# A change to a kernel

A Trainium2 kernel in raw Bass. Each change is traced through the code before it is run; then its result is given, and at the end why.

## The kernel

This version passes the check below. Parts that the changes do not touch are left out, as marked.

~~~python
from contextlib import ExitStack
import concourse.bass as bass
from concourse import mybir
P = 128
F32 = mybir.dt.float32
BF16 = mybir.dt.bfloat16
ALU = mybir.AluOpType
ACT = mybir.ActivationFunctionType
AX = mybir.AxisListType
LN_EPS = 1e-5
RMS_EPS = 1e-6
QUANT_EPS = 1e-6
N_HEADS = 4
EXP_LN = "natural_log_exp_and_others"
# ... lines 15 to 21 stand in the diff
    STATE = d["m0_Alog"].shape[2]
    HALVES = d["m0_Alog"].shape[0]
    FFN_H = d["gateT"].shape[1]
    FB = (FFN_H + P - 1) // P
    FFN_ROWS = [min(P, FFN_H - P * j) for j in range(FB)]
    MH = d["fcT"].shape[1] // P
    E = d["w1"].shape[0]
    MOE_H = d["w2"].shape[1]
    MB = MOE_H // P
    QB = T // P
# ... lines 32 to 37 stand in the diff
        def sb(name, shape, dt=F32):
            return ctx.enter_context(nc.sbuf_tensor(name, shape, dt))
        bank = ctx.enter_context(nc.psum_tensor("bank", [P, 8, T], F32))
        sems = {}
# ... lines 42 to 47 left out
        ident = sb("ident", [P, P])
        center = sb("center", [P, P])
        mean_d = sb("mean_d", [P, P])
        mean_h = sb("mean_h", [P, P])
# ... lines 52 to 59 stand in the diff
        one_col = sb("one_col", [P, 1])
        M = []
        for m in range(2):
            M.append(dict(
# ... lines 64 to 75 left out
        wgate = sb("wgate", [P, FFN_H])
        wup = sb("wup", [P, FFN_H])
        wdown = sb("wdown", [P, FB, D])
        fc = sb("fc", [P, MH * P])
        proj = sb("proj", [P, MH, D])
        lnw = sb("lnw", [P, MH])
        lnb = sb("lnb", [P, MH])
# ... lines 83 to 89 stand in the diff
        xl = sb("xl", [P, T])
        xn = [sb(f"xn{m}", [P, PAD + T]) for m in range(2)]
        rstd_m = sb("rstd_m", [P, T])
        xs = sb("xs", [P, HALVES, T])
# ... lines 94 to 98 left out
        delta = sb("delta", [P, HALVES, T])
        du = sb("du", [P, HALVES, T])
        yd = du
        dbu = sb("dbu", [P, 2, HALVES, T])
        hst = sb("hst", [P, 2, HALVES, T])
        sp_abs, sp_max = hst[:, 0], hst[:, 1]
        hc = sb("hc", [P, 4, HALVES, T])
        csb = sb("csb", [P, 2, T])
        winx = [hst[:, 0, 0, 0:HALVES * P], hst[:, 1, 0, 0:HALVES * P]]
        xkeep = sb("xkeep", [P, T])
        h0 = sb("h0", [P, T])
        nrm = sb("nrm", [P, T])
# ... lines 111 to 119 left out
        gs = sb("gs", [P, 4, T])
        gc = sb("gc", [P, 4, T])
        prob, probT = gs, gc
        x1 = sb("x1", [P, T])
# ... lines 124 to 142 stand in the diff
        MBANK, DBANK = 0, 6
        GROUPS, n = [], 0
        while n < STATE:
            size = 2 if n % PAIR_EVERY == 0 and n + 1 < STATE else 1
            GROUPS.append(tuple(range(n, n + size)))
            n += size
        GROUP_OF = [g for g, group in enumerate(GROUPS) for _ in group]
        PAIRS_UP_TO = [sum(len(x) == 2 for x in GROUPS[:g + 1]) for g in range(len(GROUPS))]
# ... lines 151 to 157 stand in the diff
                ("conv", 2), ("z", 2), ("xs", 2), ("zs", 2), ("proj", 1), ("dtrows", 1),
                ("hi", 1), ("rest", 1), ("mid", 1), ("midcopy", 1), ("lo", 1), ("dtp", 2),
                ("spabs", 2), ("spmax", 2), ("spexp", 1), ("spln", 1), ("delta", 1), ("du", 1),
# ... lines 161 to 166 left out
                ("attT", 1), ("o_mm", 1), ("h1", 1),
                ("gate_mm", FB), ("up_mm", FB), ("gs", FB), ("gu", FB), ("down_mm", 1),
# ... lines 169 to 182 stand in the diff
        def seq(t, k):
            return t[:, k, :] if isinstance(k, int) else t[:, bass.ds(k, 1), :].rearrange("p o t -> p (o t)")
        early, late = [], []
        early += [(dst[:], d[key]) for dst, key in ((center, "center"), (mean_d, "mean_d"), (norm_m, "norm_m"))]
        for m in range(2):
# ... lines 188 to 193 left out
            early.append((M[m]["wdt"][:], d[f"m{m}_dtT"]))
            early.append((M[m]["db"][:], d[f"m{m}_db"]))
            early.append((M[m]["A"][:], d[f"m{m}_Alog"].rearrange("h p n -> p h n")))
            early.append((M[m]["dskip"][:], d[f"m{m}_D"]))
# ... lines 198 to 210 stand in the diff
        @block.sync
        def _(sp):
            def load_x(k):
                sp.dma_start(xin[:], d["xT"][bass.ds(k, 1), :, :].rearrange("o p t -> (o p) t")) \
                    .then_inc(sems["x_loaded"], 16)
            load_x(0)
            for dst, src in early:
# ... lines 218 to 231 stand in the diff
                if step == 3:
                    pool.wait_ge(sems["ffn_res"], nth(k, "ffn_res"))
                    pool.tensor_tensor(x1[:], nrm[:], xkeep[:], ALU.add).then_inc(sems["x1"], 1)
            def mamba(c, side):
                for step in range(HEAD):
                    side(step)
                for n in range(STATE):
# ... lines 239 to 243 left out
                    pool.tensor_tensor(hc[:, n % 4], hst[:, n % 2],
                                       csb[:, n % 2:n % 2 + 1, :].to_broadcast([P, HALVES, T]),
                                       ALU.mult).then_inc(sems["hc"], 1)
                    if len(GROUPS[GROUP_OF[n]]) == 2 and GROUPS[GROUP_OF[n]][1] == n:
                        pool.wait_ge(sems["hc"], nth(c, "hc", n + 1))
                        pool.tensor_tensor(hc[:, (n - 1) % 4], hc[:, (n - 1) % 4], hc[:, n % 4], ALU.add) \
                            .then_inc(sems["pair"], 1)
            mamba(0, lambda step: None)
            with pool.Fori(1, SEQS) as k:
                mamba(2 * k - 1, lambda step: ff_side(k - 1, step))
# ... lines 254 to 259 stand in the diff
            act.wait_ge(sems["early_loaded"], 16 * len(early))
            for m in range(2):
                act.activation(M[m]["A"][:], M[m]["A"][:], ACT.Exp).then_inc(sems["setup_act"], 1)
            act.wait_ge(sems["setup_dve"], 1)
            def inverse_root(norm, i, var_bank, eps, tile):
                act.wait_ge(sems[norm + "_var"], nth(i, norm + "_var"))
                act.activation(tile[:], bank[:, var_bank, :], ACT.Ln, bias=eps[:]).then_inc(sems[norm + "_logged"], 1)
                act.wait_ge(sems[norm + "_logged"], nth(i, norm + "_logged"))
                act.activation(tile[:], tile[:], ACT.Exp, scale=-0.5).then_inc(sems[norm + "_rstd"], 1)
            def head_norm(c, m, k):
                act.wait_ge(sems["ln_centered"], nth(c, "ln_centered"))
                act.activation(rstd_m[:], bank[:, 0, :], ACT.Square).then_inc(sems["ln_squared"], 1)
                inverse_root("ln", c, 1, eps_ln, rstd_m)
                if m == 0:
                    act.wait_ge(sems["ln_done"], nth(c, "ln_done"))
                    act.activation(rstd_m[:], xl[:], ACT.Square).then_inc(sems["rms_squared"], 1)
                    inverse_root("rms", k, 1, eps_rms, rstd_m)
            def head_silu(c, m, follows):
                for h in range(HALVES):
# ... lines 279 to 281 left out
                    act.activation(xs[:, h], bank[:, 2 + h, :], ACT.Silu, bias=M[m]["cb"][:, h:h + 1]) \
                        .then_inc(sems["xs"], 1)
# ... lines 284 to 289 left out
            def mamba(c, m, side, follower=None):
# ... lines 291 to 313 left out
                act.wait_ge(sems["delta"], nth(c, "delta"))
                act.wait_ge(sems["spmax"], nth(c, "spmax", 2))
                for n in range(STATE):
                    for h in range(HALVES):
                        if n >= 1:
                            act.wait_ge(sems["scan"], nth(c, "scan", 2 * n - 1 + h))
                        act.activation(bank[:, 2 + h, :], delta[:, h], ACT.Exp,
                                       scale=w["A"][:, h, n:n + 1]).then_inc(sems["dA"], 1)
                    act.wait_ge(sems["cbc"], nth(c, "cbc", n + 1))
                    if n >= 2:
                        act.wait_ge(sems["hc"], nth(c, "hc", n - 1))
# ... lines 325 to 329 left out
            def attention_side(k, step):
                if step == 0:
                    act.wait_ge(sems["res"], nth(side_res(k), "res"))
                    act.activation(rstd_d[:], h0[:], ACT.Square).then_inc(sems["dn_squared"], 1)
                    act.activation(xkeep[:], xin[:], ACT.Copy).then_inc(sems["xkeep"], 1)
# ... lines 335 to 343 left out
                if 0 <= i < TILES:
# ... lines 345 to 349 left out
                    act.activation(prob[:, i % 2, 0:keys], bank[:, DBANK + i % 2, 0:keys], ACT.Exp,
                                   bias=nmax[:, i:i + 1], accum_out=psums[:, j, h:h + 1]) \
# ... lines 352 to 369 left out
            def ff_side(k, step):
# ... lines 371 to 378 left out
                            .then_inc(sems["gs"], 1)
# ... lines 380 to 385 left out
                if step == 8:
                    for j in range(MH):
                        act.wait_ge(sems["fc_mm"], nth(k, "fc_mm", j + 1))
                        act.activation(gs[:, j], bank[:, DBANK + j % 2, :], ACT.Gelu).then_inc(sems["gelu"], 1)
                    act.preload_act_table_set(EXP_LN)
                if step == 12:
                    act.wait_ge(sems["gcen"], nth(k, "gcen"))
                    act.activation(gs[:], gc[:], ACT.Square).then_inc(sems["dn_squared"], 1)
# ... lines 394 to 410 left out
            slot_pair(SEQS - 1, True)
            for step in range(SIDE_STEPS):
                ff_side(SEQS - 1, step)
# ... lines 414 to 439 stand in the diff
            dve.memset(eps_rms[:], RMS_EPS)
            dve.memset(ones[:], 1.0)
# ... lines 442 to 445 left out
            for m in range(2):
# ... lines 447 to 449 left out
                dve.tensor_tensor(w["cw"][:], w["cw"][:], winx[m].unsqueeze(1).to_broadcast([P, TAPS, HALVES * P]),
                                  ALU.mult).then_inc(sems["folded"], 1)
            def ternary_weights():
                dve.wait_ge(sems["late_loaded"], 16 * len(late))
                last = [1]
                def step_done(ins):
                    ins.then_inc(sems["setup_dve"], 1)
                    last[0] += 1
                    dve.wait_ge(sems["setup_dve"], last[0])
# ... lines 459 to 475 left out
                dve.wait_ge(sems["ln_rstd"], nth(c, "ln_rstd"))
                dve.tensor_tensor(xl[:] if m == 0 else xn[1][:, PAD:], bank[:, 0, :], rstd_m[:], ALU.mult) \
                    .then_inc(sems["ln_done"], 1)
# ... lines 479 to 483 left out
            def mamba(c, m, k, side, follower=None):
# ... lines 485 to 503 left out
                dve.tensor_tensor(delta[:], sp_max, sp_abs, ALU.add).then_inc(sems["delta"], 1)
                dve.wait_ge(sems["delta"], nth(c, "delta"))
                dve.tensor_tensor(du[:], delta[:], xs[:], ALU.mult).then_inc(sems["du"], 1)
                side(4)
                side(5)
                dve.wait_ge(sems["du"], nth(c, "du"))
# ... lines 510 to 522 left out
                        dve.wait_ge(sems["hc"], nth(c, "hc", n - 1))
# ... lines 524 to 539 left out
                dst, res = (h0[:], xl[:]) if m == 0 else (seq(x3, k), x2[:])
                dve.tensor_tensor(dst, bank[:, 1, :], res, ALU.add).then_inc(sems["res"], 1)
# ... lines 542 to 565 left out
            def ff_side(k, step):
# ... lines 567 to 572 left out
                        dve.wait_ge(sems["gs"], nth(k, "gs", j + 1))
# ... lines 574 to 582 left out
                if step == 11:
                    dve.wait_ge(sems["gmean"], nth(k, "gmean"))
                    dve.tensor_tensor(gc[:], gs[:], bank[:, DBANK:DBANK + 1, :].to_broadcast([P, MH, T]),
                                      ALU.subtract).then_inc(sems["gcen"], 1)
                if step == 15:
                    dve.wait_ge(sems["pj_mm"], nth(k, "pj_mm"))
                    dve.wait_ge(sems["dn_rstd"], nth(4 * k + 3, "dn_rstd"))
                    dve.tensor_tensor(h1[:], bank[:, DBANK, :], rstd_d[:], ALU.mult).then_inc(sems["pj_scaled"], 1)
# ... lines 591 to 605 left out
            with dve.Fori(1, SEQS - 1) as k:
                slot_pair(k, False)
            slot_pair(SEQS - 1, True)
            for step in range(SIDE_STEPS):
# ... lines 610 to 656 stand in the diff
                return pe.matmul(dst, lhsT, rhs, start=start, stop=stop)
            def ternary_weights():
                pe.wait_ge(sems["setup_dve"], 3)
                pe.wait_ge(sems["res"], 1)
                mm(bank[:, 0, 0:2], ones[:], absr[:]).then_inc(sems["setup_pe"], 1)
                pe.wait_ge(sems["setup_dve"], SETUP_DONE[0] - 1)
                for j in range(MH):
                    last = mm(bank[:, 0, 2:3], proj[:, j, :], lnb[:, j:j + 1], j == 0, j == MH - 1)
                last.then_inc(sems["setup_pe"], 1)
                pe.wait_ge(sems["setup_dve"], SETUP_DONE[0])
            def variance(norm, i, dst_bank, tile):
                pe.wait_ge(sems[norm + "_squared"], nth(i, norm + "_squared"))
                mm(bank[:, dst_bank, :], mean_d[:], tile[:]).then_inc(sems[norm + "_var"], 1)
            def head_norm(c, m, k):
                if m == 0:
                    pe.wait_ge(sems["x_loaded"], nth(k, "x_loaded", 16))
                else:
                    pe.wait_ge(sems["x2"], nth(k, "x2"))
                mm(bank[:, 0, :], center[:], (xin if m == 0 else x2)[:]).then_inc(sems["ln_centered"], 1)
                variance("ln", c, 1, rstd_m)
            def head_conv(c, m, k, follows):
# ... lines 678 to 681 left out
                    pe.wait_ge(sems["ln_done"], nth(c, "ln_done"))
                for h in range(HALVES):
                    for tap in range(TAPS):
                        last = mm(bank[:, 2 + h, :], M[m]["cw"][:, tap, P * h:P * h + P], xn[m][:, tap:tap + T],
# ... lines 686 to 691 left out
            def mamba(c, m, k, side, late_side, follower=None):
# ... lines 693 to 698 left out
                for h in range(HALVES):
                    pe.wait_ge(sems["xs"], nth(c, "xs", h + 1))
                    last = mm(bank[0:rows, 0, :], w["wx"][:, h, :], xs[:, h], h == 0, h == HALVES - 1)
# ... lines 702 to 721 left out
                def accumulate(g):
                    first = GROUPS[g][0]
                    if len(GROUPS[g]) == 2:
                        pe.wait_ge(sems["pair"], nth(c, "pair", PAIRS_UP_TO[g]))
                    else:
                        pe.wait_ge(sems["hc"], nth(c, "hc", first + 1))
                    for h in range(HALVES):
                        last = mm(bank[:, 4 + h, :], ident[:], hc[:, first % 4, h], g == 0, g == len(GROUPS) - 1)
# ... lines 730 to 774 left out
            def attention_late(k, step):
# ... lines 776 to 794 left out
                if step == SIDE_STEPS - 1:
                    pe.wait_ge(sems["att"], nth(k, "att"))
                    for j in range(QB):
                        last = pe.transpose(bank[:, DBANK, P * j:P * j + P], att[:, j, :], ident[:])
# ... lines 799 to 801 left out
            def ff_side(k, step):
# ... lines 803 to 808 left out
                            pe.wait_ge(sems["gs"], nth(k, "gs", j - 1))
# ... lines 810 to 814 left out
                            pe.wait_ge(sems["gs"], nth(k, "gs", j + 2))
# ... lines 816 to 819 left out
                if step == 3:
                    for j, rows in enumerate(FFN_ROWS):
                        pe.wait_ge(sems["gu"], nth(k, "gu", max(j + 1, 2)))
                        last = mm(bank[:, DBANK, :], wdown[0:rows, j, :], gc[0:rows, j], j == 0, j == FB - 1)
# ... lines 824 to 837 left out
                if step == 10:
                    pe.wait_ge(sems["gelu"], nth(k, "gelu", MH))
                    for j in range(MH):
                        last = mm(bank[:, DBANK, :], mean_h[:], gs[:, j], j == 0, j == MH - 1)
                    last.then_inc(sems["gmean"], 1)
                if step == 13:
                    pe.wait_ge(sems["dn_squared"], nth(4 * k + 3, "dn_squared"))
                    for j in range(MH):
                        last = mm(bank[:, DBANK + 1, :], mean_h[:], gs[:, j], j == 0, j == MH - 1)
                    last.then_inc(sems["dn_var"], 1)
                if step == 14:
                    for j in range(MH):
                        last = mm(bank[:, DBANK, :], projw[:, j, :], gc[:, j], j == 0, j == MH - 1)
                    last.then_inc(sems["pj_mm"], 1)
# ... lines 852 to 870 left out
            for step in range(SIDE_STEPS):
                ff_side(SEQS - 1, step)
            pe.wait_ge(sems["res"], nth(2 * SEQS - 2, "res"))
            head_norm(2 * SEQS - 1, 1, SEQS - 1)
# ... lines 875 to 914 stand in the diff
    from concourse import mybir
    from concourse.bass_utils import run_bass_kernel_spmd
    a = {k: np.asarray(v) for k, v in a.items()}
    x = a["L0_attn_x"]
    SEQS, T, D = x.shape
    f32 = np.float32
    half_cols = lambda v: v.reshape(2, 128).T
    STATE, E, QB, BCR = 16, 8, T // 128, 32
    xp = a["L0_attn_x_proj_w"]
    eye = np.eye(128, dtype=f32)
    pick = np.zeros((3 * BCR, BCR, 128), f32)
# ... lines 926 to 934 stand in the diff
    put = {
        "xT": x.transpose(0, 2, 1),
# ... lines 937 to 944 stand in the diff
        "m0_cb": half_cols(a["L0_attn_conv_b"]), "m0_wx": xp.T, "m0_dtT": a["L0_attn_dt_w"].T,
        "m0_db": half_cols(a["L0_attn_dt_b"]), "m0_Alog": a["L0_attn_A_log"].reshape(2, 128, STATE),
# ... lines 947 to 959 left out
    for name in ("pick", "ident16", "causal"):
        put[name] = put[name].astype(ml_dtypes.bfloat16)
    nc = bacc.Bacc("TRN2", target_bir_lowering=False, num_devices=1)
    arrays, dram = {}, {}
    for name, v in put.items():
# ... lines 965 to 971 stand in the diff
~~~

## The check

Each version is built for the chip and then run in the instruction-level simulator with its race detector on. The run must end, and the outputs must be finite and agree with the reference within bounds. A version can fail by a data race, a semaphore race, a deadlock, NaN or inf, wrong values, a read of memory that it has not written, or a refusal by the build. The simulator fills memory that was never written with NaN and refuses most reads of bytes that still belong to an earlier tile. The race detector takes semaphore waits and drains, with what follows from them, as order. Queue order serves between TensorE's matmuls and transposes, except in the row-tile case below; on another engine it does not order a compute instruction's write after an earlier compute instruction's read, whatever the distance. It also counts as data races, when nothing orders them, two engines on one PSUM bank and 32-partition quadrant, reads included; two matmuls from different row tiles of one tiling mode into one bank and quadrant; and two Pool instructions in which different Q7 cores both read or both write the same 16 partitions, the cores being counted from each operand's start partition. A wait on an engine's compute instruction covers its earlier compute instructions. Most reads of SBUF or PSUM bytes last written under another tensor's name are refused, padding included.

## Change 1, to the kernel above

~~~diff
--- before.py
+++ after.py
@@ -15,7 +15,7 @@
 PAIR_EVERY = 3
 PER = {}
 SETUP_DONE = []
-def build(nc, d, out):
+def build(nc, d, sorted_rows, out):
     SEQS, D, T = d["xT"].shape
     TAPS = d["m0_cw"].shape[0]
     PAD = TAPS - 1
@@ -32,6 +32,10 @@
     HD = D // N_HEADS
     SCALE = float(HD) ** -0.5
     BCR = 2 * STATE
+    G = SEQS * QB
+    NT = d["blank"].shape[0] // P
+    ROW = d["blank"].shape[1]
+    MEAN, RSTD, PROB, TOKEN = D, D + 1, D + 2, D + 3
     DTR = {0: 1, 1: d["m1_dtT"].shape[0]}
     assert D == P and T == 512 and HALVES == 2
     with ExitStack() as ctx:
@@ -52,8 +56,12 @@
         ones = sb("ones", [P, P])
         causal = sb("causal", [P, P], BF16)
         pick = sb("pick", [3 * BCR, BCR, P], BF16)
-        eminus = sb("eminus", [P, QB, E])
-        rowpick = sb("rowpick", [E, E, P])
+        eminus = sb("eminus", [P, E])
+        token_id = sb("token_id", [P, G])
+        earlier = sb("earlier", [P, P])
+        new_expert = sb("new_expert", [P, E, G])
+        tile_starts = sb("tile_starts", [P, G])
+        tile_id = sb("tile_id", [P, NT])
         ident16 = sb("ident16", [P, P], BF16)
         eps_ln = sb("eps_ln", [P, 1])
         eps_rms = sb("eps_rms", [P, 1])
@@ -83,7 +91,7 @@
         projw = sb("projw", [P, MH, D])
         projb = sb("projb", [P, 1])
         router = sb("router", [P, E])
-        router_b = sb("router_b", [1, E])
+        router_b = sb("router_b", [P, E])
         w1 = sb("w1", [P, E, 2 * MOE_H])
         w2 = sb("w2", [P, E, MB, D])
         xin = sb("xin", [P, T])
@@ -124,19 +132,34 @@
         att = x1[:].rearrange("p (j n) -> p j n", j=QB)
         x2 = sb("x2", [P, T])
         x3 = sb("x3", [P, SEQS, T])
-        n3 = nrm
-        lg = sb("lg", [P, QB, E])
-        lmax = sb("lmax", [P, QB])
-        le = sb("le", [P, QB, E])
-        lsum = sb("lsum", [P, QB])
-        lprob = sb("lprob", [P, QB])
-        eqm = sb("eqm", [P, QB, E])
-        cand = sb("cand", [P, QB, E])
-        first = sb("first", [P, QB])
-        onehot = sb("onehot", [P, QB, E])
-        gate = sb("gate", [P, QB, E])
-        gateT = sb("gateT", [E, T])
-        gbc, es, eg, ey = hst[:, 0], hst[:, 1], delta, du
+        router_c = sb("router_c", [P, E])
+        stats = sb("stats", [P, G, 6])
+        meanvar = sb("meanvar", [P, G, 2])
+        lg = sb("lg", [P, G, E])
+        lmax = sb("lmax", [P, G])
+        le = sb("le", [P, G, E])
+        lsum = sb("lsum", [P, G])
+        cand = sb("cand", [P, G, E])
+        first = sb("first", [P, G])
+        onehot = sb("onehot", [P, E, G])
+        upto = sb("upto", [P, E, G])
+        place = sb("place", [P, E, G])
+        starts = sb("starts", [P, E, G])
+        tiles_of = sb("tiles_of", [P, E])
+        tiles_upto = sb("tiles_upto", [P, E])
+        tiles_before = sb("tiles_before", [P, E])
+        row_f = sb("row_f", [P, G])
+        row_of = sb("row_of", [P, G], mybir.dt.uint32)
+        past = sb("past", [P, NT, E])
+        expert_f = sb("expert_f", [P, NT])
+        expert_of = sb("expert_of", [P, NT], mybir.dt.int32)
+        target = sb("target", [P, 2], mybir.dt.uint32)
+        trows = hc[:].rearrange("p a h t -> p (a h t)")[:, 0:G * ROW].rearrange("p (g w) -> p g w", w=ROW)
+        srows = hc[:].rearrange("p a h t -> p (a h t)")[:, 0:NT * ROW].rearrange("p (g w) -> p g w", w=ROW)
+        nrow = gs[:, 0, 0:2 * D].rearrange("p (s n) -> p s n", s=2)
+        xT = gs[:, 1, 0:2 * P].rearrange("p (s n) -> p s n", s=2)
+        orow = gs[:, 2, 0:2 * D].rearrange("p (s n) -> p s n", s=2)
+        es, ey, eyT = delta, du, xs
         absr = sb("absr", [P, 2])
         thr = sb("thr", [P, 4])
         qtmp, qtmp2 = x1, x2
@@ -151,7 +174,7 @@
         TILES = N_HEADS * QB
         for name, per in (
                 ("early_loaded", 0), ("late_loaded", 0), ("folded", 0), ("setup_dve", 0), ("setup_act", 0), ("setup_pe", 0),
-                ("x_loaded", 16), ("out_stored", 16), ("xkeep", 1), ("outs_ready", 1),
+                ("x_loaded", 16), ("out_stored", 16), ("xkeep", 1),
                 ("ln_centered", 1), ("ln_squared", 1), ("ln_var", 1), ("ln_logged", 1), ("ln_rstd", 1), ("ln_done", 1),
                 ("rms_squared", 1), ("rms_var", 1), ("rms_logged", 1), ("rms_rstd", 1), ("rms_done", 1),
                 ("dn_squared", 1), ("dn_var", 1), ("dn_logged", 1), ("dn_rstd", 1), ("dn_done", 1), ("dn_centered", 1),
@@ -169,14 +192,18 @@
                 ("ffn_res", 1), ("x1", 1),
                 ("fc_mm", MH), ("gelu", MH), ("gmean", 1), ("gcen", 1), ("pj_mm", 1), ("pj_scaled", 1),
                 ("x2", 1),
-                ("logit_mm", 1), ("lmax", 1), ("lsub", 1), ("lexp", 1), ("lsum", 1), ("lprob", 1),
-                ("eqm", 1), ("cand", 1), ("first", 1), ("onehot", 1), ("gate", 1), ("gateT_mm", 1),
-                ("gateT", 1), ("gbc_mm", E), ("gbc", E), ("ea_mm", E * MB), ("eg_mm", E * MB),
-                ("es", E * MB), ("eg", E * MB), ("ey", E * MB), ("ew2", E * MB)):
+("router_mm", 1), ("router_c", 1), ("xrow_mm", SEQS), ("xrow", SEQS), ("logit_mm", 1), ("stats", G),
+                ("meanvar", G), ("mlog", 1), ("rstd", 1), ("lscaled", 1), ("lbiased", 1), ("lmax", 1), ("lsub", 1),
+                ("lexp", 1), ("lsum", 1), ("eqm", 1), ("cand", 1), ("first", 1), ("onehot", 1), ("count_mm", 1),
+                ("route", 0), ("rows_made", 0), ("row_of", 1), ("experts", 1), ("scattered", 16), ("blanked", 16),
+                ("srows_first", 16), ("srows_rest", 16),
+                ("nrow", 1), ("xT_mm", 1), ("xT", 1), ("ea_mm", 1), ("eg_mm", 1), ("es", 1), ("ey", 1),
+                ("eyT_mm", 1), ("eyT", 1), ("down_e", 1), ("target", 1), ("orow", 1)):
             PER[name] = per
             sems[name] = ctx.enter_context(nc.semaphore(name))
         def nth(i, name, k=1):
             return i * PER[name] + k
+        FIRST_TILES = 4
         HEAD = 6
         SIDE_STEPS = HEAD + STATE
         TILE0 = 3
@@ -198,13 +225,15 @@
             early.append((M[m]["wo"][:], d[f"m{m}_wo"].rearrange("(h p) n -> p h n", p=P)))
         early += [(pick[:], d["pick"]), (ident[:], d["ident"])]
         late += [(dst[:], d[key]) for dst, key in (
-            (mean_h, "mean_h"), (causal, "causal"), (ident16, "ident16"), (eminus, "eminus"), (rowpick, "rowpick"),
+            (mean_h, "mean_h"), (causal, "causal"), (ident16, "ident16"), (eminus, "eminus"), (token_id, "token_id"),
+            (earlier, "earlier"), (new_expert, "new_expert"), (tile_starts, "tile_starts"), (tile_id, "tile_id"),
             (norm_a, "norm_a"), (norm_f, "norm_f"), (wq, "qT"), (wk, "kT"), (wv, "vT"), (wo, "oT"),
-            (wgate, "gateT"), (wup, "upT"), (fc, "fcT"), (router, "router"), (router_b, "router_b"),
+            (wgate, "gateT"), (wup, "upT"), (fc, "fcT"), (router, "router"),
             (lnw, "lnw"), (lnb, "lnb"))]
         for j, rows in enumerate(FFN_ROWS):
             late.append((wdown[0:rows, j, :], d["downT"][P * j:P * j + rows, :]))
         late.append((proj[:], d["projT"].rearrange("(j p) n -> p j n", p=P)))
+        late.append((router_b[:], d["router_b"].to_broadcast([P, E])))
         late.append((w1[:], d["w1"].rearrange("e p n -> p e n")))
         late.append((w2[:], d["w2"].rearrange("e (j p) n -> p e j n", p=P)))
         block = ctx.enter_context(nc.Block())
@@ -218,14 +247,14 @@
                 sp.dma_start(dst, src).then_inc(sems["early_loaded"], 16)
             for dst, src in late:
                 sp.dma_start(dst, src).then_inc(sems["late_loaded"], 16)
+            sp.dma_start(sorted_rows, d["blank"]).then_inc(sems["blanked"], 16)
             with sp.Fori(1, SEQS) as k:
                 sp.wait_ge(sems["xkeep"], nth(k - 1, "xkeep"))
                 load_x(k)
-            with sp.Fori(0, SEQS) as b:
-                sp.wait_ge(sems["outs_ready"], nth(b, "outs_ready"))
-                sp.dma_start(out[bass.ds(b, 1), :, :].rearrange("o p t -> (o p) t"), seq(x3, b)) \
-                    .then_inc(sems["out_stored"], 16)
-            sp.wait_ge(sems["out_stored"], 16 * SEQS)
+            sp.wait_ge(sems["scattered"], nth(0, "scattered", 16 * G))
+            by_tile = sorted_rows.rearrange("(i p) w -> p i w", p=P)
+            sp.dma_start(srows[:, 0:FIRST_TILES, :], by_tile[:, 0:FIRST_TILES, :]).then_inc(sems["srows_first"], 16)
+            sp.dma_start(srows[:, FIRST_TILES:, :], by_tile[:, FIRST_TILES:, :]).then_inc(sems["srows_rest"], 16)
         @block.gpsimd
         def _(pool):
             def ff_side(k, step):
@@ -254,6 +283,20 @@
                 mamba(2 * k, lambda step: None)
             ff_side(SEQS - 1, 3)
             mamba(2 * SEQS - 1, lambda step: None)
+            pool.wait_ge(sems["blanked"], 16)
+            pool.wait_ge(sems["rows_made"], 5)
+            pool.wait_ge(sems["row_of"], 1)
+            for g in range(G):
+                pool.indirect_dma_start(sorted_rows, bass.IndirectOffsetOnAxis(row_of[:, g:g + 1], 0),
+                                        trows[:, g, :], None).then_inc(sems["scattered"], 16)
+            with pool.Fori(0, NT // 2) as pair:
+                for s in range(2):
+                    pool.wait_ge(sems["orow"], nth(2 * pair + s, "orow"))
+                    pool.wait_ge(sems["target"], nth(2 * pair + s, "target"))
+                    pool.wait_ge(sems["row_of"], 1)
+                    pool.indirect_dma_start(out, bass.IndirectOffsetOnAxis(target[:, s:s + 1], 0),
+                                            orow[:, s, :], None).then_inc(sems["out_stored"], 16)
+            pool.wait_ge(sems["out_stored"], 16 * NT)
         @block.scalar
         def _(act):
             act.preload_act_table_set(EXP_LN)
@@ -414,26 +457,50 @@
             head_norm(2 * SEQS - 1, 1, SEQS - 1)
             head_silu(2 * SEQS - 1, 1, True)
             mamba(2 * SEQS - 1, 1, lambda step: None)
-            with act.Fori(0, SEQS) as b:
-                act.preload_act_table_set(EXP_LN)
-                act.wait_ge(sems["ln_centered"], nth(b + 2 * SEQS, "ln_centered"))
-                act.activation(rstd_m[:], bank[:, 0, :], ACT.Square).then_inc(sems["ln_squared"], 1)
-                inverse_root("ln", b + 2 * SEQS, 1, eps_ln, rstd_m)
-                act.wait_ge(sems["lsub"], nth(b, "lsub"))
-                act.activation(le[:], lg[:], ACT.Exp).then_inc(sems["lexp"], 1)
-                act.wait_ge(sems["gateT_mm"], nth(b, "gateT_mm"))
-                act.activation(gateT[:], bank[0:E, 0, :], ACT.Copy).then_inc(sems["gateT"], 1)
-                for e in range(E):
-                    act.wait_ge(sems["gbc_mm"], nth(b, "gbc_mm", e + 1))
-                    if e >= 2:
-                        act.wait_ge(sems["ey"], nth(b, "ey", MB * (e - 1)))
-                    act.activation(gbc[:, e % 2], bank[:, 0, :], ACT.Copy).then_inc(sems["gbc"], 1)
-                    for j in range(MB):
-                        i = e * MB + j
-                        act.wait_ge(sems["ea_mm"], nth(b, "ea_mm", i + 1))
-                        if i >= 2:
-                            act.wait_ge(sems["eg"], nth(b, "eg", i - 1))
-                        act.activation(es[:, i % 2], bank[:, 2 + i % 2, :], ACT.Silu).then_inc(sems["es"], 1)
+            act.preload_act_table_set(EXP_LN)
+            act.wait_ge(sems["router_mm"], 1)
+            act.activation(router_c[:], bank[:, 4, 0:E], ACT.Copy).then_inc(sems["router_c"], 1)
+            act.wait_ge(sems["res"], nth(2 * SEQS - 1, "res"))
+            for b in range(SEQS):
+                act.wait_ge(sems["xrow_mm"], nth(0, "xrow_mm", b + 1))
+                act.activation(trows[:, QB * b:QB * b + QB, 0:D], bank[:, b, :].rearrange("p (j n) -> p j n", n=D),
+                               ACT.Copy).then_inc(sems["xrow"], 1)
+            act.wait_ge(sems["meanvar"], nth(0, "meanvar", G))
+            act.activation(trows[:, :, RSTD], meanvar[:, :, 1], ACT.Ln, bias=eps_ln[:]).then_inc(sems["mlog"], 1)
+            act.wait_ge(sems["mlog"], 1)
+            act.activation(trows[:, :, RSTD], trows[:, :, RSTD], ACT.Exp, scale=-0.5).then_inc(sems["rstd"], 1)
+            act.wait_ge(sems["lsub"], 1)
+            act.activation(le[:], lg[:], ACT.Exp).then_inc(sems["lexp"], 1)
+            def turned(i, s):
+                act.wait_ge(sems["xT_mm"], nth(i, "xT_mm"))
+                act.activation(xT[:, s], bank[:, 0, 0:P], ACT.Copy).then_inc(sems["xT"], 1)
+            def silu_of(i, s, reused):
+                act.wait_ge(sems["ea_mm"], nth(i, "ea_mm"))
+                if reused:
+                    act.wait_ge(sems["ey"], nth(i - 2, "ey"))
+                act.activation(es[:, s], bank[:, 1 + s, :], ACT.Silu).then_inc(sems["es"], 1)
+            def hidden_turned(i, s, reused):
+                act.wait_ge(sems["eyT_mm"], nth(i, "eyT_mm"))
+                if reused:
+                    act.wait_ge(sems["down_e"], nth(i - 2, "down_e"))
+                act.activation(eyT[:, s], bank[:, 5, :], ACT.Copy).then_inc(sems["eyT"], 1)
+            turned(0, 0)
+            for i in range(2):
+                silu_of(i, i, False)
+                turned(i + 1, 1 - i)
+                if i >= 1:
+                    hidden_turned(0, 0, False)
+            with act.Fori(1, NT // 2 - 1) as pair:
+                for s in range(2):
+                    silu_of(2 * pair + s, s, True)
+                    turned(2 * pair + s + 1, 1 - s)
+                    hidden_turned(2 * pair + s - 1, 1 - s, True)
+            for i in range(NT - 2, NT + 1):
+                if i < NT:
+                    silu_of(i, i % 2, True)
+                if i + 1 < NT:
+                    turned(i + 1, (i + 1) % 2)
+                hidden_turned(i - 1, (i - 1) % 2, True)
         @block.vector
         def _(dve):
             dve.memset(eps_ln[:], LN_EPS)
@@ -610,47 +677,114 @@
                 ff_side(SEQS - 1, step)
             head_ln(2 * SEQS - 1, 1)
             mamba(2 * SEQS - 1, 1, SEQS - 1, lambda step: None)
-            with dve.Fori(0, SEQS) as b:
-                dve.wait_ge(sems["ln_rstd"], nth(b + 2 * SEQS, "ln_rstd"))
-                dve.tensor_tensor(n3[:], bank[:, 0, :], rstd_m[:], ALU.mult).then_inc(sems["ln_done"], 1)
-                dve.wait_ge(sems["logit_mm"], nth(b, "logit_mm"))
-                logits = bank[:, 2, 0:QB * E].rearrange("p (j e) -> p j e", e=E)
-                dve.tensor_reduce(lmax[:], logits, AX.X, ALU.max).then_inc(sems["lmax"], 1)
-                dve.wait_ge(sems["lmax"], nth(b, "lmax"))
-                dve.tensor_tensor(lg[:], logits, lmax[:].unsqueeze(2).to_broadcast([P, QB, E]),
-                                  ALU.subtract).then_inc(sems["lsub"], 1)
-                dve.wait_ge(sems["lsub"], nth(b, "lsub"))
-                dve.tensor_scalar(eqm[:], lg[:], 0.0, None, ALU.is_ge).then_inc(sems["eqm"], 1)
-                dve.wait_ge(sems["eqm"], nth(b, "eqm"))
-                dve.tensor_tensor(cand[:], eqm[:], eminus[:], ALU.mult).then_inc(sems["cand"], 1)
-                dve.wait_ge(sems["cand"], nth(b, "cand"))
-                dve.tensor_reduce(first[:], cand[:], AX.X, ALU.min).then_inc(sems["first"], 1)
-                dve.wait_ge(sems["first"], nth(b, "first"))
-                dve.tensor_tensor(onehot[:], eminus[:], first[:].unsqueeze(2).to_broadcast([P, QB, E]),
-                                  ALU.is_equal).then_inc(sems["onehot"], 1)
-                dve.wait_ge(sems["lexp"], nth(b, "lexp"))
-                dve.tensor_reduce(lsum[:], le[:], AX.X, ALU.add).then_inc(sems["lsum"], 1)
-                dve.wait_ge(sems["lsum"], nth(b, "lsum"))
-                dve.reciprocal(lprob[:], lsum[:]).then_inc(sems["lprob"], 1)
-                dve.wait_ge(sems["lprob"], nth(b, "lprob"))
-                dve.wait_ge(sems["onehot"], nth(b, "onehot"))
-                dve.tensor_tensor(gate[:], onehot[:], lprob[:].unsqueeze(2).to_broadcast([P, QB, E]),
-                                  ALU.mult).then_inc(sems["gate"], 1)
-                for e in range(E):
-                    for j in range(MB):
-                        i = e * MB + j
-                        dve.wait_ge(sems["es"], nth(b, "es", i + 1))
-                        dve.wait_ge(sems["eg_mm"], nth(b, "eg_mm", i + 1))
-                        dve.tensor_tensor(eg[:, i % 2], es[:, i % 2], bank[:, 4 + i % 2, :], ALU.mult) \
-                            .then_inc(sems["eg"], 1)
-                        dve.wait_ge(sems["eg"], nth(b, "eg", i + 1))
-                        dve.wait_ge(sems["gbc"], nth(b, "gbc", e + 1))
-                        if i >= 2:
-                            dve.wait_ge(sems["ew2"], nth(b, "ew2", i - 1))
-                        dve.tensor_tensor(ey[:, i % 2], eg[:, i % 2], gbc[:, e % 2], ALU.mult) \
-                            .then_inc(sems["ey"], 1)
-                dve.wait_ge(sems["ew2"], nth(b, "ew2", E * MB))
-                dve.tensor_tensor(seq(x3, b), bank[:, 6, :], seq(x3, b), ALU.add).then_inc(sems["outs_ready"], 1)
+            for g in range(G):
+                if g % QB == 0:
+                    dve.wait_ge(sems["xrow"], nth(0, "xrow", g // QB + 1))
+                dve.bn_stats(stats[:, g, :], trows[:, g, 0:D]).then_inc(sems["stats"], 1)
+            for g in range(G):
+                dve.wait_ge(sems["stats"], nth(0, "stats", g + 1))
+                dve.bn_aggr(meanvar[:, g, :], stats[:, g, :]).then_inc(sems["meanvar"], 1)
+            dve.tensor_copy(trows[:, :, TOKEN], token_id[:]).then_inc(sems["rows_made"], 1)
+            dve.wait_ge(sems["meanvar"], nth(0, "meanvar", G))
+            dve.tensor_copy(trows[:, :, MEAN], meanvar[:, :, 0]).then_inc(sems["rows_made"], 1)
+            dve.wait_ge(sems["logit_mm"], 1)
+            dve.wait_ge(sems["rstd"], 1)
+            logits = bank[:, 4, 0:G * E].rearrange("p (g e) -> p g e", e=E)
+            dve.tensor_tensor(lg[:], logits, trows[:, :, RSTD:RSTD + 1].to_broadcast([P, G, E]), ALU.mult) \
+                .then_inc(sems["lscaled"], 1)
+            dve.wait_ge(sems["lscaled"], 1)
+            dve.tensor_tensor(lg[:], lg[:], router_b[:].unsqueeze(1).to_broadcast([P, G, E]), ALU.add) \
+                .then_inc(sems["lbiased"], 1)
+            dve.wait_ge(sems["lbiased"], 1)
+            dve.tensor_reduce(lmax[:], lg[:], AX.X, ALU.max).then_inc(sems["lmax"], 1)
+            dve.wait_ge(sems["lmax"], 1)
+            dve.tensor_tensor(lg[:], lg[:], lmax[:].unsqueeze(2).to_broadcast([P, G, E]),
+                              ALU.subtract).then_inc(sems["lsub"], 1)
+            dve.wait_ge(sems["lsub"], 1)
+            dve.scalar_tensor_tensor(cand[:], lg[:], 0.0, eminus[:].unsqueeze(1).to_broadcast([P, G, E]),
+                                     ALU.is_ge, ALU.mult).then_inc(sems["cand"], 1)
+            dve.wait_ge(sems["cand"], 1)
+            dve.tensor_reduce(first[:], cand[:], AX.X, ALU.min).then_inc(sems["first"], 1)
+            dve.wait_ge(sems["first"], 1)
+            dve.tensor_tensor(onehot[:], eminus[:].unsqueeze(2).to_broadcast([P, E, G]),
+                              first[:].unsqueeze(1).to_broadcast([P, E, G]), ALU.is_equal).then_inc(sems["onehot"], 1)
+            dve.wait_ge(sems["lexp"], 1)
+            dve.tensor_reduce(lsum[:], le[:], AX.X, ALU.add).then_inc(sems["lsum"], 1)
+            dve.wait_ge(sems["lsum"], 1)
+            dve.reciprocal(trows[:, :, PROB], lsum[:]).then_inc(sems["rows_made"], 1)
+            step = [0]
+            def routed(ins):
+                ins.then_inc(sems["route"], 1)
+                step[0] += 1
+                dve.wait_ge(sems["route"], step[0])
+            flat = lambda t: t[:].rearrange("p e g -> p (e g)")
+            ranks = bank[:, 5, 0:E * G].rearrange("p (e g) -> p e g", g=G)
+            totals = bank[:, 6, 0:E * G].rearrange("p (e g) -> p e g", g=G)
+            dve.wait_ge(sems["count_mm"], 1)
+            routed(dve.tensor_tensor_scan(flat(upto), flat(new_expert), bank[:, 6, 0:E * G], 0.0, ALU.mult, ALU.add))
+            dve.tensor_tensor(place[:], upto[:], totals, ALU.subtract).then_inc(sems["rows_made"], 1)
+            routed(dve.tensor_tensor(starts[:], upto[:, :, G - 1:G].to_broadcast([P, E, G]),
+                                     tile_starts[:].unsqueeze(1).to_broadcast([P, E, G]), ALU.is_gt))
+            dve.wait_ge(sems["rows_made"], 4)
+            dve.tensor_tensor(place[:], place[:], ranks, ALU.add).then_inc(sems["rows_made"], 1)
+            routed(dve.tensor_reduce(tiles_of[:], starts[:], AX.X, ALU.add))
+            routed(dve.tensor_tensor_scan(tiles_upto[:], ones[:, 0:E], tiles_of[:], 0.0, ALU.mult, ALU.add))
+            dve.tensor_tensor(past[:], tiles_upto[:].unsqueeze(1).to_broadcast([P, NT, E]),
+                              tile_id[:].unsqueeze(2).to_broadcast([P, NT, E]), ALU.is_le).then_inc(sems["route"], 1)
+            routed(dve.tensor_tensor(tiles_before[:], tiles_upto[:], tiles_of[:], ALU.subtract))
+            step[0] += 1
+            dve.wait_ge(sems["route"], step[0])
+            dve.wait_ge(sems["rows_made"], 5)
+            routed(dve.scalar_tensor_tensor(place[:], tiles_before[:].unsqueeze(2).to_broadcast([P, E, G]), float(P),
+                                            place[:], ALU.mult, ALU.add))
+            routed(dve.tensor_tensor(place[:], place[:], onehot[:], ALU.mult))
+            routed(dve.tensor_reduce(row_f[:], place[:].rearrange("p e g -> p g e"), AX.X, ALU.add))
+            dve.tensor_copy(row_of[:], row_f[:]).then_inc(sems["row_of"], 1)
+            routed(dve.tensor_reduce(expert_f[:], past[:], AX.X, ALU.add))
+            dve.tensor_scalar(expert_of[:], expert_f[:], float(E - 1), None, ALU.min).then_inc(sems["experts"], 1)
+            def normalized(i, s, reused, index):
+                if reused:
+                    dve.wait_ge(sems["xT_mm"], nth(i - 2, "xT_mm"))
+                dve.tensor_scalar(nrow[:, s], index(0, D), index(MEAN, MEAN + 1), index(RSTD, RSTD + 1),
+                                  ALU.subtract, ALU.mult).then_inc(sems["nrow"], 1)
+            def gated(i, s, reused):
+                dve.wait_ge(sems["es"], nth(i, "es"))
+                dve.wait_ge(sems["eg_mm"], nth(i, "eg_mm"))
+                if reused:
+                    dve.wait_ge(sems["eyT_mm"], nth(i - 2, "eyT_mm"))
+                dve.tensor_tensor(ey[:, s], es[:, s], bank[:, 3 + s, :], ALU.mult).then_inc(sems["ey"], 1)
+            def finished(i, s, reused, index):
+                if reused:
+                    dve.wait_ge(sems["out_stored"], nth(i - 2, "out_stored", 16))
+                dve.tensor_scalar(target[:, s:s + 1], index(TOKEN, TOKEN + 1), 0.0, None, ALU.add) \
+                    .then_inc(sems["target"], 1)
+                dve.wait_ge(sems["down_e"], nth(i, "down_e"))
+                dve.scalar_tensor_tensor(orow[:, s], bank[:, 6 + s, 0:D], index(PROB, PROB + 1), index(0, D),
+                                         ALU.mult, ALU.add).then_inc(sems["orow"], 1)
+            def of_tile(i):
+                if isinstance(i, int):
+                    return lambda a, b: srows[:, i, a:b]
+                return lambda a, b: srows[:, bass.ds(i, 1), a:b].rearrange("p o w -> p (o w)")
+            dve.wait_ge(sems["srows_first"], 16)
+            for i in range(2):
+                normalized(i, i, False, of_tile(i))
+            for i in range(2):
+                gated(i, i, False)
+                normalized(i + 2, i, True, of_tile(i + 2))
+            dve.wait_ge(sems["srows_rest"], 16)
+            for i in range(2, 4):
+                gated(i, i - 2, True)
+                normalized(i + 2, i - 2, True, of_tile(i + 2))
+                finished(i - 2, i - 2, False, of_tile(i - 2))
+            with dve.Fori(2, NT // 2 - 1) as pair:
+                for s in range(2):
+                    gated(2 * pair + s, s, True)
+                    normalized(2 * pair + s + 2, s, True, of_tile(2 * pair + s + 2))
+                    finished(2 * pair + s - 2, s, True, of_tile(2 * pair + s - 2))
+            for i in range(NT - 2, NT + 2):
+                if i < NT:
+                    gated(i, i % 2, True)
+                finished(i - 2, i % 2, True, of_tile(i - 2))
         @block.tensor
         def _(pe):
             def mm(dst, lhsT, rhs, start=True, stop=True):
@@ -875,40 +1009,75 @@
             head_conv(2 * SEQS - 1, 1, SEQS - 1, True)
             mamba(2 * SEQS - 1, 1, SEQS - 1, nothing, nothing)
             pe.wait_ge(sems["res"], nth(2 * SEQS - 1, "res"))
-            with pe.Fori(0, SEQS) as b:
-                mm(bank[:, 0, :], center[:], seq(x3, b)).then_inc(sems["ln_centered"], 1)
-                variance("ln", b + 2 * SEQS, 1, rstd_m)
-                pe.wait_ge(sems["ln_done"], nth(b + 2 * SEQS, "ln_done"))
+            mm(bank[:, 4, 0:E], center[:], router[:]).then_inc(sems["router_mm"], 1)
+            for b in range(SEQS):
                 for j in range(QB):
-                    mm(bank[:, 2, E * j:E * j + E], n3[:, P * j:P * j + P], router[:], True, False)
-                    last = mm(bank[:, 2, E * j:E * j + E], ones[0:1, :], router_b[:], False, True)
-                last.then_inc(sems["logit_mm"], 1)
-                pe.wait_ge(sems["gate"], nth(b, "gate"))
-                for j in range(QB):
-                    last = pe.transpose(bank[0:E, 0, P * j:P * j + P], gate[:, j, :], ident[:])
-                last.then_inc(sems["gateT_mm"], 1)
-                pe.wait_ge(sems["gateT"], nth(b, "gateT"))
-                def down(i):
-                    pe.wait_ge(sems["ey"], nth(b, "ey", i + 1))
-                    mm(bank[:, 6, :], w2[:, i // MB, i % MB, :], ey[:, i % 2], i == 0, i == E * MB - 1) \
-                        .then_inc(sems["ew2"], 1)
-                for e in range(E):
-                    if e >= 1:
-                        pe.wait_ge(sems["gbc"], nth(b, "gbc", e))
-                    mm(bank[:, 0, :], rowpick[:, e, :], gateT[:]).then_inc(sems["gbc_mm"], 1)
-                    for j in range(MB):
-                        i = e * MB + j
-                        if i >= 2:
-                            pe.wait_ge(sems["eg"], nth(b, "eg", i - 1))
-                        mm(bank[:, 2 + i % 2, :], w1[:, e, P * j:P * j + P], n3[:]) \
-                            .then_inc(sems["ea_mm"], 1)
-                        mm(bank[:, 4 + i % 2, :], w1[:, e, MOE_H + P * j:MOE_H + P * j + P], n3[:]) \
-                            .then_inc(sems["eg_mm"], 1)
-                        if i >= 2:
-                            down(i - 2)
-                down(E * MB - 2)
-                down(E * MB - 1)
-                pe.wait_ge(sems["outs_ready"], nth(b, "outs_ready"))
+                    last = pe.transpose(bank[:, b, P * j:P * j + P], x3[:, b, P * j:P * j + P], ident[:])
+                last.then_inc(sems["xrow_mm"], 1)
+            pe.wait_ge(sems["router_c"], 1)
+            for g in range(G):
+                last = mm(bank[:, 4, E * g:E * g + E], x3[:, g // QB, P * (g % QB):P * (g % QB) + P], router_c[:])
+            last.then_inc(sems["logit_mm"], 1)
+            pe.wait_ge(sems["onehot"], 1)
+            mm(bank[:, 5, 0:E * G], earlier[:], onehot[:].rearrange("p e g -> p (e g)"))
+            mm(bank[:, 6, 0:E * G], ones[:], onehot[:].rearrange("p e g -> p (e g)")).then_inc(sems["count_mm"], 1)
+            def turn(i, s):
+                pe.wait_ge(sems["nrow"], nth(i, "nrow"))
+                pe.transpose(bank[:, 0, 0:P], nrow[:, s], ident[:]).then_inc(sems["xT_mm"], 1)
+            def expert(i):
+                return nc.values_load(expert_of[0:1, i:i + 1] if isinstance(i, int) else expert_of[0:1, bass.ds(i, 1)],
+                                      engines=[mybir.EngineType.PE], min_val=0, max_val=E - 1,
+                                      skip_runtime_bounds_check_because="clamped to the last expert on the chip")
+            def up(i, s, reused):
+                e = expert(i)
+                of_expert = w1[:, bass.ds(e, 1), :].rearrange("p o n -> p (o n)")
+                pe.wait_ge(sems["xT"], nth(i, "xT"))
+                if reused:
+                    pe.wait_ge(sems["es"], nth(i - 2, "es"))
+                mm(bank[:, 1 + s, :], xT[:, s], of_expert[:, 0:MOE_H]).then_inc(sems["ea_mm"], 1)
+                if reused:
+                    pe.wait_ge(sems["ey"], nth(i - 2, "ey"))
+                mm(bank[:, 3 + s, :], xT[:, s], of_expert[:, MOE_H:]).then_inc(sems["eg_mm"], 1)
+            def turn_hidden(i, s):
+                pe.wait_ge(sems["ey"], nth(i, "ey"))
+                if not (isinstance(i, int) and i == 0):
+                    pe.wait_ge(sems["eyT"], nth(i - 1, "eyT"))
+                for j in range(MB):
+                    last = pe.transpose(bank[:, 5, P * j:P * j + P], ey[:, s, P * j:P * j + P], ident[:])
+                last.then_inc(sems["eyT_mm"], 1)
+            def down(i, s, reused):
+                e = expert(i)
+                of_expert = w2[:, bass.ds(e, 1), :, :].rearrange("p o j n -> p (o j) n")
+                pe.wait_ge(sems["eyT"], nth(i, "eyT"))
+                if reused:
+                    pe.wait_ge(sems["orow"], nth(i - 2, "orow"))
+                for j in range(MB):
+                    last = mm(bank[:, 6 + s, 0:D], eyT[:, s, P * j:P * j + P], of_expert[:, j, :], j == 0, j == MB - 1)
+                last.then_inc(sems["down_e"], 1)
+            pe.wait_ge(sems["experts"], 1)
+            turn(0, 0)
+            for i in range(4):
+                up(i, i % 2, i >= 2)
+                turn(i + 1, 1 - i % 2)
+                if i >= 1:
+                    turn_hidden(i - 1, 1 - i % 2)
+                if i >= 2:
+                    down(i - 2, i % 2, False)
+            with pe.Fori(2, NT // 2 - 1) as pair:
+                for s in range(2):
+                    i = 2 * pair + s
+                    up(i, s, True)
+                    turn(i + 1, 1 - s)
+                    turn_hidden(i - 1, 1 - s)
+                    down(i - 2, s, True)
+            for i in range(NT - 2, NT + 2):
+                if i < NT:
+                    up(i, i % 2, True)
+                if i + 1 < NT:
+                    turn(i + 1, (i + 1) % 2)
+                if i - 1 < NT:
+                    turn_hidden(i - 1, (i - 1) % 2)
+                down(i - 2, i % 2, True)
 def kernel(**a):
     import numpy as np
     import concourse.bacc as bacc
@@ -926,9 +1095,11 @@
     for part in range(3):
         for n in range(BCR):
             pick[part * BCR + n, n, :] = 1
-    rowpick = np.zeros((E, E, 128), f32)
-    for e in range(E):
-        rowpick[e, e, :] = 1
+    TOKENS = SEQS * T
+    G = TOKENS // 128
+    NT = G + E + (G + E) % 2
+    blank = np.zeros((NT * 128, D + 4), f32)
+    blank[:, -1] = TOKENS + np.arange(NT * 128)
     heads = np.repeat(np.arange(2), 2)
     def per_head(w):
         return w.reshape(2, 32, D)[heads].reshape(128, D).T
@@ -937,8 +1108,13 @@
         "ident": eye, "ident16": eye, "center": eye - f32(1 / 128), "mean_d": np.full((128, 128), 1 / 128, f32),
         "mean_h": np.full((128, 128), 1 / 512, f32),
         "causal": np.triu(np.full((128, 128), -1e30, f32), 1),
-        "pick": pick, "rowpick": rowpick,
-        "eminus": np.broadcast_to(np.arange(E, dtype=f32) - E, (128, QB, E)),
+        "pick": pick, "blank": blank,
+        "eminus": np.broadcast_to(np.arange(E, dtype=f32) - E, (128, E)),
+        "token_id": np.arange(TOKENS, dtype=f32).reshape(G, 128).T,
+        "earlier": np.triu(np.ones((128, 128), f32), 1),
+        "new_expert": np.broadcast_to((np.arange(G) > 0).astype(f32), (128, E, G)),
+        "tile_starts": np.broadcast_to(128 * np.arange(G, dtype=f32), (128, G)),
+        "tile_id": np.broadcast_to(np.arange(NT, dtype=f32), (128, NT)),
         "norm_m": a["L0_attn_norm_m_w"][:, None], "norm_a": a["L0_attn_norm_attn_w"][:, None],
         "norm_f": a["L0_attn_norm_ffn_w"][:, None],
         "m0_win": a["L0_attn_in_proj_w"].T, "m0_cw": a["L0_attn_conv_w"][:, 0, :].T,
@@ -965,7 +1141,8 @@
         v = np.ascontiguousarray(v)
         arrays["in_" + name] = v
         dram[name] = nc.dram_tensor("in_" + name, v.shape, mybir.dt.from_np(v.dtype), kind="ExternalInput").ap()
-    out = nc.dram_tensor("out_xT", (SEQS, D, T), mybir.dt.float32, kind="ExternalOutput").ap()
-    build(nc, dram, out)
+    out = nc.dram_tensor("out_rows", (TOKENS + NT * 128, D), mybir.dt.float32, kind="ExternalOutput").ap()
+    sorted_rows = nc.dram_tensor("sorted_rows", (NT * 128, D + 4), mybir.dt.float32).ap()
+    build(nc, dram, sorted_rows, out)
     r = run_bass_kernel_spmd(nc, [arrays], core_ids=[0])
-    return r.results[0]["out_xT"].transpose(0, 2, 1)
+    return r.results[0]["out_rows"][0:TOKENS].reshape(SEQS, T, D)
~~~

### Trace

1. Hunks in order.
- Signature: adds `sorted_rows`. Constants: `G`, `NT`, `ROW` and the column indices.
- SBUF: `rowpick`, `gateT`, `gate` go; routing tables and `stats`, `meanvar`, `place`, `row_of`, `expert_of`, `target` come. `trows`/`srows` alias `hc`; `nrow`, `xT`, `orow` alias `gs`; `es`, `ey`, `eyT` are `delta`, `du`, `xs`.
- Semaphores: the MoE set is replaced; `outs_ready` goes.
- Loads: routing constants, broadcast `router_b`.
- SP: fills `sorted_rows`, later loads `srows`. Pool: G scatters, then NT scatters to `out`.
- ACT, DVE, PE: dense experts are replaced by a pipeline over NT sorted tiles, banks 0 to 7.
- Host: new constants, row output.

2. Shapes. `by_tile` and the banks `b` need SEQS at most 4, since bank 4 holds `router_mm`. SEQS itself is in the inputs, not printed; with 4, G = 16, NT = 24, ROW = 132. `hc` has 4·2·512 = 4096 floats; `trows` takes 2112, `srows` 3168. Both fit. SBUF loses about 7 KB and gains about 6 KB. MOE_H must be 512 for `bank[:, 1 + s, :]`; its value is not printed.

3. Can `trows` hit live `hc` data? ACT waits `res` of the last mamba, which follows PE's accumulation of `hc`. DVE itself issued that `res`, after waiting for PE. Columns 0:D come from ACT, RSTD from ACT, and MEAN, PROB, TOKEN from DVE. All 132 columns are written before the scatter: Pool waits `rows_made` 5 (TOKEN, MEAN, PROB, place, place+ranks) and `row_of`, and DVE passed `rstd` before `lscaled`. Every byte has a writer.

4. Does `srows` overwrite `trows` too early? SP waits `nth(0, "scattered", 16 * G)` = 256, the total of all scatters, so no partial mixture can meet it. `blanked` is waited by Pool before the first scatter. The two loads use separate semaphores, and DVE waits `srows_first` before tiles 0 to 3 and `srows_rest` before tile 4.

5. Routing arithmetic. `upto` is a scan reset at g = 0 by `new_expert`; `upto - totals` is exclusive; `earlier[k,m]` is 1 for k < m, so `ranks` counts earlier tokens of the group. `starts` sums to ceil(total/128). `past` counts finished experts, clamped to 7. Since at most G+E-1 = 23 tiles are used, 24 suffice. Blank tokens TOKENS+row are distinct, and `out` has TOKENS+3072 rows.

6. `route` counts: scan 1, starts 2, tiles_of 3, tiles_upto 4, past 5, tiles_before 6. The helper waits 5, then the explicit wait is 6. All later steps follow. `rows_made` 4 and 5 agree with step 3.

7. Values of the router. `center` is symmetric, so `router_c` = center·router; logits times `rstd` plus bias equals the normalized product. `le` is exp(lg - max), and PROB is 1/sum. `orow` = expert·PROB + x. Consistent with the removed gate and residual.

8. PSUM, middle trip i = 6, s = 0. `up` writes bank 1 after `es` 5 (tile 4) and bank 3 after `ey` 5. `turn(7)` writes bank 0 after `up(6)` waited `xT(6)`. `turn_hidden(5)` waits `eyT(4)` before bank 5. `down(4)` waits `orow(2)` before bank 6. No two engines meet in a bank. Early bank 4, 5 and 6 readers on DVE precede `experts`.

9. SBUF slots. `xT[:, s]` for tile i+1: its `xT_mm` follows `up(i-1)` on PE, and the wait covers it. `es` waits `ey(i-2)`, `ey` waits `eyT_mm(i-2)`, `eyT` waits `down_e(i-2)`, `nrow` waits `xT_mm(i-2)`. The first ACT trip, `hidden_turned(1)`, waits for -1+1 = 0, which is harmless because slot 1 is fresh.

10. Deadlock? PE runs up(i), turn(i+1), turn_hidden(i-1), down(i-2). ACT runs silu(i), turned(i+1), hidden(i-1). DVE runs gated(i), normalized(i+2), finished(i-2). Each wait points to an earlier stage or trip. Tails: DVE's i = 22 to 25 finishes tiles 20 to 23; PE's downs reach 23; ACT's hidden reaches 23; Pool makes 24 stores. No cycle.

11. Is the reuse of `orow` and `target` guarded? Pool per tile waits `orow`, `target` and `row_of`, then issues a DMA with `.then_inc(sems["out_stored"], 16)`. It never waits on `out_stored` inside the loop. DVE in `finished(i)` does `dve.wait_ge(sems["out_stored"], nth(i - 2, "out_stored", 16))`.

12. Numbers. finished(0) and finished(1) wait for no store. So DMA 0 and DMA 1 can both be in flight. finished(2) waits for 16, meaning DMA 0, then overwrites slot 0. Nothing orders DMA 1's issue behind DMA 0's completion. Eight increments of DMA 0 and eight of DMA 1 also make 16. Middle, tile 10: the wait is for 144, meant as DMAs 0 to 8, while DMA 9 may run, because finished(9) waited only through DMA 7. Last, tile 23: the wait is 352 with DMA 22 in flight. The pattern holds on every trip.

13. Does the queue close it? The Trainium skill's DMA page says a DMA's sixteen increments come from engines that finish independently, and that two in-flight DMAs sharing a semaphore can let a wait pass early; it asks for one semaphore per in-flight slot. It also denies ordering between DMAs through one engine. Pool's queue order therefore covers issue, not completion. Could another chain imply DMA 0 is complete? `down_e(2)` depends on `orow(0)`, not on its store. None does. In time, a tile's matmuls probably outlast a store, so values would likely stay right; the missing order remains.

14. Other `then_inc` 16 users: `scattered`, `early_loaded`, `late_loaded` and the final `out_stored` wait for totals, as do `blanked`, `srows_first` and `srows_rest` with one DMA each; `x_loaded` has the next load behind `xkeep`. Only the per-tile `out_stored` wait is partial. The G scatters write one DRAM tensor unordered, but to distinct rows.

15. Weighing: routing, banks and tails hold. The fault found is the shared `out_stored` in a two-slot rotation, first met at finished(2): a wait that increments of two unordered DMAs can meet. It is present on every schedule as missing order, ahead of any overwrite of `orow`. The forecast is a semaphore race. The doubt is whether the detector takes stores of one Pool queue as completing in order.

Verdict before the run: it fails with a semaphore race (chance of passing: 40 in 100).

### Result

The version failed with a semaphore race.

~~~text
SemaphoreRace: DVE (I-6501) waits for semaphore $107 out_stored >= 16, which can be met by Pool (I-663) (incremented it to 16) and also by Pool (I-671) (incremented it to 32): on hardware the wait may pass after either.
~~~

## Trying a fix

Step 12 found this. DVE I-6501 is the wait of `finished(2)` for `out_stored` >= 16; Pool I-663 and I-671, taking $107 to 16 and 32, are the stores of tiles 0 and 1. Each `orow`/`target` slot needs its own store semaphore.

~~~diff
--- before.py
+++ after.py
@@ -175,5 +175,5 @@
         for name, per in (
                 ("early_loaded", 0), ("late_loaded", 0), ("folded", 0), ("setup_dve", 0), ("setup_act", 0), ("setup_pe", 0),
-                ("x_loaded", 16), ("out_stored", 16), ("xkeep", 1),
+                ("x_loaded", 16), ("out_stored0", 8), ("out_stored1", 8), ("xkeep", 1),
                 ("ln_centered", 1), ("ln_squared", 1), ("ln_var", 1), ("ln_logged", 1), ("ln_rstd", 1), ("ln_done", 1),
                 ("rms_squared", 1), ("rms_var", 1), ("rms_logged", 1), ("rms_rstd", 1), ("rms_done", 1),
@@ -296,6 +296,7 @@
                     pool.wait_ge(sems["row_of"], 1)
                     pool.indirect_dma_start(out, bass.IndirectOffsetOnAxis(target[:, s:s + 1], 0),
-                                            orow[:, s, :], None).then_inc(sems["out_stored"], 16)
-            pool.wait_ge(sems["out_stored"], 16 * NT)
+                                            orow[:, s, :], None).then_inc(sems[f"out_stored{s}"], 16)
+            for s in range(2):
+                pool.wait_ge(sems[f"out_stored{s}"], 16 * (NT // 2))
         @block.scalar
         def _(act):
@@ -756,5 +757,5 @@
             def finished(i, s, reused, index):
                 if reused:
-                    dve.wait_ge(sems["out_stored"], nth(i - 2, "out_stored", 16))
+                    dve.wait_ge(sems[f"out_stored{s}"], nth(i - 2 - s, f"out_stored{s}", 16))
                 dve.tensor_scalar(target[:, s:s + 1], index(TOKEN, TOKEN + 1), 0.0, None, ALU.add) \
                     .then_inc(sems["target"], 1)
~~~

A slot's next store follows the DVE wait for its previous one, so no uncounted increment can meet that wait. With 8 per tile the counts are 16 for tiles 2 and 3, 16 * (pair - 1) in the loop, 176 for tiles 22 and 23, and 192 at the end. One more semaphore is taken. The remaining risk is a fault this one hid, such as the unordered stores into `out`, though their rows are distinct, or wrong values. Chance of passing: 85 in 100.

The patched version passed the check.

The run confirms the split by slot: stores of one slot are now ordered through DVE's wait, and no fault was hidden behind the first. The patched version was not run on a chip. The patch cures the fault and adds no order beyond need: stores of the two slots may still overlap. It gives up one more semaphore. The other waits that 16-count increments feed, at the printed places, name totals or follow ordered loads.

## Why change 1 failed

The deciding rule is the DMA page's in the Trainium skill, as step 13 gives it: the increments come one by one from engines that finish independently. Before the change, SP stored separate slices of `x3` and waited only for the total of `out_stored`, with no slot to reuse.

A chip is exposed too: the page reports stale data on trn2 from this pattern. Here `orow[:, 0]` could be rewritten while store 0 still reads it. How often was not measured.

The trace in hindsight. The forecast before the run of change 1 was right. Steps 11 to 13 decided it: the Pool loop with no wait on `out_stored`, the wait of 16 with stores 0 and 1 in flight, and queue order rejected as completion order. The recounts 144 for tile 10 and 352 for tile 23 hold.

Step 2 is loose in "gains about 6 KB": with G = 16 and NT = 24 the new and resized tensors total 6824 bytes per partition, against 7136 removed; space still shrinks. Step 2 is false in tying `by_tile` to SEQS of at most 4: `by_tile` only splits the NT·128 rows of `sorted_rows`, and that limit comes from the banks `b`.

Step 2's SEQS of 4 and MOE_H of 512 are inferences from unprinted shapes. Step 3's "after waiting for PE" rests on left-out lines. Step 13's "probably outlast a store" is a guess.

The failing result settles step 15's doubt for this wait: the checker does not take the increments of two stores of one Pool queue on one semaphore as ordered. The pass of the patched version bears out step 15's finding that the shared semaphore was the fault.

To carry over. When a change rotates DMA stores through two slots, check each increment that a slot's wait does not count: it must be ordered after that wait, or after the increments that the wait counts. Issue order on one queue gives neither. One semaphore per slot gives the first here, because a slot's next store is issued only after the wait for its previous one.
